# A change to a kernel

A Trainium2 kernel in raw Bass. Each change is traced through the code before it is run; then its result is given, and at the end why.

## The inputs

From the reference program:

~~~python
kernel_name = 'mk_adaln_d1_jaxref_r8_09cd5b'
_drawn_inputs = setup_inputs
def setup_inputs(seed: int=0):
    np.random.seed(seed)
    _w = jnp.asarray
    def _L0_attn_setup():
        import jax, jax.numpy as jnp
        import numpy as np
        D = 128
        key = jax.random.key(seed)
        ks = jax.random.split(key, 7)
        s = 1.0 / np.sqrt(D)
        return {'x': jax.random.normal(ks[0], (4, 256, D), dtype=jnp.float32), 'Wq': jax.random.uniform(ks[1], (D, D), jnp.float32, -s, s), 'bq': jax.random.uniform(ks[2], (D,), jnp.float32, -s, s), 'Wk': jax.random.uniform(ks[3], (D, D), jnp.float32, -s, s), 'bk': jax.random.uniform(ks[4], (D,), jnp.float32, -s, s), 'Wv': jax.random.uniform(ks[5], (D, D), jnp.float32, -s, s), 'bv': jax.random.uniform(ks[6], (D,), jnp.float32, -s, s)}
    _L0_attn_in = _L0_attn_setup()
    def _L0_ffn_setup():
        import jax, jax.numpy as jnp
        import numpy as np
        EMBED_DIM = 128
        HIDDEN_DIM = 512
        NUM_EXPERTS = 8
        TOP_K = 2
        key = jax.random.key(seed)
        ks = jax.random.split(key, 4)
        std1 = float(np.sqrt(2.0 / EMBED_DIM))
        std2 = float(np.sqrt(2.0 / HIDDEN_DIM))
        x = jax.random.normal(ks[0], (1, 256, EMBED_DIM), dtype=jnp.float32)
        w_router = jax.random.normal(ks[1], (EMBED_DIM, NUM_EXPERTS), dtype=jnp.float32) * 0.02
        w1 = jax.random.normal(ks[2], (NUM_EXPERTS, EMBED_DIM, HIDDEN_DIM), dtype=jnp.float32) * std1
        b1 = jnp.zeros((NUM_EXPERTS, HIDDEN_DIM), dtype=jnp.float32)
        w2 = jax.random.normal(ks[3], (NUM_EXPERTS, HIDDEN_DIM, EMBED_DIM), dtype=jnp.float32) * std2
        b2 = jnp.zeros((NUM_EXPERTS, EMBED_DIM), dtype=jnp.float32)
        return {'x': x, 'w_router': w_router, 'w1': w1, 'b1': b1, 'w2': w2, 'b2': b2}
    _L0_ffn_in = _L0_ffn_setup()
    _L0_c = _w((lambda *s: np.random.randn(*s).astype(np.float32) * 0.05)(4, 128))
    _L0_wmod = _w((lambda *s: np.random.randn(*s).astype(np.float32) * 0.05)(128, 6 * 128) * 128 ** (-0.5))
    _d = {'L0_attn_x': _L0_attn_in['x'], 'L0_attn_Wq': _L0_attn_in['Wq'], 'L0_attn_bq': _L0_attn_in['bq'], 'L0_attn_Wk': _L0_attn_in['Wk'], 'L0_attn_bk': _L0_attn_in['bk'], 'L0_attn_Wv': _L0_attn_in['Wv'], 'L0_attn_bv': _L0_attn_in['bv'], 'L0_ffn_w_router': _L0_ffn_in['w_router'], 'L0_ffn_w1': _L0_ffn_in['w1'], 'L0_ffn_b1': _L0_ffn_in['b1'], 'L0_ffn_w2': _L0_ffn_in['w2'], 'L0_ffn_b2': _L0_ffn_in['b2'], 'L0_c': _L0_c, 'L0_wmod': _L0_wmod}
    _x0 = _d['L0_attn_x']
    _d['L0_attn_x'] = jax.random.normal(jax.random.fold_in(jax.random.key(seed), 1), (4, 1024, 128), dtype=_x0.dtype)
    del _x0
    return _d
def setup_inputs(seed=0):
    import zlib
    import numpy as np
    out = dict(_drawn_inputs(seed))
    spreads = {'L0_ffn_b1': (0.0, 0.8), 'L0_ffn_b2': (0.0, 0.8)}
    factors = {'L0_attn_bq': 3.924, 'L0_attn_bk': 8.0, 'L0_attn_bv': 3.66}
    for name, (base, spread) in spreads.items():
        noise = np.random.default_rng([zlib.crc32(name.encode()), seed]).standard_normal(out[name].shape)
        drawn = base * np.exp(spread * noise) if base else spread * noise
        out[name] = jnp.asarray(drawn.astype(out[name].dtype))
    for name, factor in factors.items():
        out[name] = (out[name] * factor).astype(out[name].dtype)
    return out
~~~

## The kernel

This version passes the check below. Parts that the changes do not touch are left out, as marked.

~~~python
from contextlib import ExitStack
import concourse.bass as bass
from concourse import mybir
ALU = mybir.AluOpType
ACT = mybir.ActivationFunctionType
AX = mybir.AxisListType
F32 = mybir.dt.float32
F32R = mybir.dt.float32r
I32 = mybir.dt.int32
U32 = mybir.dt.uint32
P = 128
D = 128
B = 4
SEQ = 1024
TPB = SEQ // P
NT = B * TPB
GQ = 4
NG = NT // GQ
E = 8
HID = 512
HB = HID // P
TOPK = 2
HALVES = 2
HT = NT // HALVES
TILES = (HT * P * TOPK + E * (P - 1)) // P
TILES += TILES % 2
ROW = D + 2
PAIRS = NT * P * TOPK
NSLOT = HALVES * TILES * P
EPS = 1e-5
THR = HT
ROUNDS_A = {2: ("P", 0), 3: ("P", 2), 4: ("P", 3), 5: ("P", 4), 6: ("P", 5), 7: ("P", 7)}
ROUNDS_B = {0: ("G", 2), 1: ("G", 0), 2: ("P", 1), 3: ("G", 1), 4: ("G", 2), 5: ("G", 0), 6: ("P", 6), 7: ("G", 1)}
MODS = {(0, "a"): 0, (0, "b"): 1, (1, "a"): 2, (1, "b"): 3}
TAIL = {NT + 1: (None, ("G", NG - 2, 0)), NT + 2: (None, ("G", NG - 1, 0)),
        NT + 3: (("G", NG - 2, 1), ("G", NG - 2, 2)), NT + 4: (("G", NG - 1, 1), ("G", NG - 1, 2))}
STEPS = NT + 5
ROUTE0 = HT + 8
NBUF = 4
ALL_TILES = HALVES * TILES
CHUNK = 4
NCHUNK = NT // CHUNK
def rounds_of(i, where):
    if i > NT:
        return TAIL[i]["ab".index(where)]
    if where == "a" and i == ROUTE0 + 2:
        return ("R", 0, 0)
    if (i, where) in MODS:
        return ("M", MODS[i, where], 0)
    r = (ROUNDS_A if where == "a" else ROUNDS_B).get(i % TPB)
    if r is None:
        return None
    kind, n = r
    if kind == "P":
        b = i // TPB + 1
        return ("P", b, n) if b < B else None
    last = {0: 9, 1: 11, 2: 12}[n]
    if (i - last) % GQ or i < last:
        return None
    return ("G", (i - last) // GQ, n)
def parts_of(i):
    if i == NT + 1:
        return [(NG - 1, n) for n in range(4)]
    return [((i - 5) // GQ, (i - 5) % GQ)] if 5 <= i <= NT else []
def all_rounds():
    order = [("P", 0, n) for n in range(8)]
    for i in range(STEPS):
        order += [r for r in (rounds_of(i, "a"), rounds_of(i, "b")) if r]
    return order + [("R", 1, 0)]
def schedule():
    order = [("attend", i) for i in range(NT + 3)]
    order += [("tile", -1), ("tile", 0), ("attend", NT + 3), ("tile", 1), ("tile", 2), ("attend", NT + 4)]
    for t in range(3, ALL_TILES + 1):
        order.append(("tile", t))
        if t % 2 and 5 <= t < 5 + 2 * ROUTE_STAGES:
            order.append(("route", (t - 5) // 2))
        n, rest = divmod(t - TILES - 8, 6)
        if rest == 0 and 0 <= n < NCHUNK // HALVES:
            order.append(("chunk", n))
    return order + [("chunk", n) for n in range(NCHUNK // HALVES, NCHUNK)]
ROUTE_STAGES = 7
def build(nc, x, Wq, bq, Wk, bk, Wv, bv, w_router, w1, b1, w2, b2, c, wmod, out):
    NTH = {r: n for n, r in enumerate(all_rounds())}
    ORDER = schedule()
    with ExitStack() as ctx:
        def sb(name, shape, dt=F32):
            return ctx.enter_context(nc.sbuf_tensor(name, shape, dt))
        def sem(name):
            return ctx.enter_context(nc.semaphore(name))
        ps_s = ctx.enter_context(nc.psum_tensor("ps_s", [P, 2, SEQ], F32))
        ps_t = ctx.enter_context(nc.psum_tensor("ps_t", [P, TPB, P], F32))
        ps_o = ctx.enter_context(nc.psum_tensor("ps_o", [P, GQ * P], F32))
        ps_m = ctx.enter_context(nc.psum_tensor("ps_m", [P, GQ * P], F32))
        ident = sb("ident", [P, P])
        before = sb("before", [P, P])
# ... lines 96 to 101 left out
        x_sb = sb("x_sb", [P, NT, D])
# ... lines 103 to 111 left out
        mod_b = sb("mod_b", [P, B, 3, D])
# ... lines 113 to 129 left out
        v_sb = sb("v_sb", [P, 2, TPB, D])
        nmax = sb("nmax", [P, NT])
        rsum = sb("rsum", [P, NT])
        rinv = sb("rinv", [P, NT])
        probs = sb("probs", [P, 2, SEQ])
        pT = sb("pT", [P, 2, TPB, GQ * P])
# ... lines 136 to 140 left out
        h2 = sb("h2", [P, NT, ROW])
# ... lines 142 to 149 left out
        top_w = sb("top_w", [P, NT, 8])
# ... lines 151 to 163 left out
        slot_i = sb("slot_i", [P, HALVES, TOPK, HT], I32)
# ... lines 165 to 177 left out
        yy = pT[:, 1].rearrange("p a b -> p (a b)").rearrange("p (n t kd) -> p n t kd", n=4, t=CHUNK)
# ... lines 179 to 181 left out
        slots_dram = nc.dram_tensor("slots", (NSLOT, ROW), F32, kind="Internal").ap()
        y_dram = nc.dram_tensor("pairs", (PAIRS + NSLOT, D), F32, kind="Internal").ap()
        S = {n: sem(n) for n in (
            "ident_ready w_loaded x_loaded c_loaded wmod_loaded w1_loaded w2_loaded bias_loaded "
            "mod_mm mod_ready c_exp_ready c_silu_ready wT_mm wT_hi_ready wT_lo_ready "
            "var1_ready rstd1_ready var2_ready rstd2_ready z1_ready dve_chain pool_chain act_chain "
            "m_filled m_freed h_hi_ready h_lo_ready qk_hi qk_lo v_ready "
            "scores max_ready exp_ready turned copied pv_part o_scaled h2_ready "
            "h2T_ready logits_ready route_sub route_exp route_hot route_slots route_tiles blank_ready "
            "slots_blank scattered_0 scattered_1 x_in_0 x_in_1 x_in_2 x_in_3 xT_mm xT_ready hid_mm tile_weights gelu_ready "
            "y_mm y_ready dst_ready y_out_0 y_out_1 y_out_2 y_out_3 y_in_0 y_in_1 y_in_2 y_in_3 combined out_done").split()}
        def s(name):
            return S[name]
        x_t = x.rearrange("b (t p) d -> p (b t) d", p=P)
        out_t = out.rearrange("b (t p) d -> p (b t) d", p=P)
        y_pairs = y_dram[0:PAIRS].rearrange("(t p k) d -> p t (k d)", p=P, k=TOPK)
        def ps_h(t):
            return ps_s[:, t % 2, 0:HID]
        def ps_x(t):
            return ps_s[:, t % 2, 512:512 + P]
        def ps_y(t):
            return ps_t[:, t % 2 * 4]
        def bank_of(r):
            kind, who, n = r
            if kind != "P" or who or n == 0:
                return ps_m[:]
            if n <= 4:
                return ps_s[:, (n - 1) // 2, (n - 1) % 2 * 512:(n - 1) % 2 * 512 + 512]
            return {5: ps_t[:, 4:8].rearrange("p a b -> p (a b)"), 6: ps_o[:],
                    7: ps_t[:, 0:4].rearrange("p a b -> p (a b)")}[n]
        def load_expert(eng, t):
            return eng.value_load(tile_i[0:1, t:t + 1], min_val=0, max_val=E - 1)
        block = ctx.enter_context(nc.Block())
        @block.sync
        def _(sp):
            for b in range(B):
                sp.dma_start(x_sb[:, b * TPB:(b + 1) * TPB], x_t[:, b * TPB:(b + 1) * TPB]).then_inc(s("x_loaded"), 16)
                if b == 0:
                    for h, w in enumerate((Wq, Wk, Wv)):
                        sp.dma_start(w_raw[:, h], w).then_inc(s("w_loaded"), 16)
                    sp.dma_start(wmod_sb, wmod.rearrange("k (j f) -> k j f", j=6)).then_inc(s("wmod_loaded"), 16)
                sp.wait_ge(s("x_loaded"), 16 * (b + 1))
            sp.dma_start(w2_sb[:], w2.rearrange("e (j p) d -> p e j d", p=P)).then_inc(s("w2_loaded"), 16)
            sp.wait_ge(s("blank_ready"), 1)
            sp.dma_start(slots_dram.rearrange("(p t) r -> p t r", p=P),
                         blank[:].rearrange("p (o r) -> p o r", o=1).to_broadcast([P, ALL_TILES, ROW])).then_inc(s("slots_blank"), 16)
            sp.dma_start(w1_sb[:], w1.rearrange("e k h -> k e h")).then_inc(s("w1_loaded"), 16)
            sp.dma_start(b2_bc[:], b2.rearrange("(o e) d -> o (e d)", o=1).to_broadcast([P, E * D])).then_inc(s("bias_loaded"), 16)
            sp.dma_start(b1_cols[:], b1.rearrange("e (j p) -> p (e j)", p=P), allow_slow_non_contiguous=True).then_inc(s("bias_loaded"), 16)
            def load_tile(t):
                if t % TILES == 0:
                    sp.wait_ge(s(f"scattered_{t // TILES}"), 16 * TOPK * HT)
                if t >= NBUF:
                    sp.wait_ge(s("xT_mm"), t - NBUF + 1)
                    sp.wait_ge(s("dst_ready"), t - NBUF + 1)
                sp.dma_start(xs[:, t % NBUF], slots_dram[t * P:(t + 1) * P]).then_inc(s(f"x_in_{t % NBUF}"), 16)
            def load_pairs(half):
                n_out = (half + 1) * TILES // NBUF
                for u in range(NBUF):
                    sp.wait_ge(s(f"y_out_{u}"), 16 * n_out)
                for n in range(4):
                    if half:
                        sp.wait_ge(s("combined"), n + 1)
                    else:
                        sp.wait_ge(s("pv_part"), NT)
                    a = half * HT + n * CHUNK
                    sp.dma_start(yy[:, n], y_pairs[:, a:a + CHUNK]).then_inc(s(f"y_in_{n}"), 16)
            def store(n):
                sp.wait_ge(s("combined"), n + 1)
                sp.dma_start(out_t[:, n * CHUNK:(n + 1) * CHUNK], x_sb[:, n * CHUNK:(n + 1) * CHUNK]).then_inc(s("out_done"), 16)
            for t in range(NBUF - 1):
                load_tile(t)
            for what, n in ORDER:
                if what == "tile" and 0 <= n < ALL_TILES - NBUF + 1:
                    load_tile(n + NBUF - 1)
                if what == "tile" and n == TILES + 4:
                    load_pairs(0)
                if what == "tile" and n > TILES + 10 and (n - TILES - 10) % 6 == 0 and (n - TILES - 10) // 6 <= 4:
                    store((n - TILES - 10) // 6 - 1)
            load_pairs(1)
            for n in range(4, NCHUNK):
                store(n)
            sp.wait_ge(s("out_done"), 16 * NCHUNK)
        @block.gpsimd
        def _(pool):
            chain = [0]
            def link(ins):
                chain[0] += 1
                ins.then_inc(s("pool_chain"), 1)
                pool.wait_ge(s("pool_chain"), chain[0])
            nc.gpsimd.memset(ident[:], 0.0).then_inc(s("pool_chain"), 1)
            nc.gpsimd.memset(before[:], 0.0).then_inc(s("pool_chain"), 1)
            nc.gpsimd.memset(ones[:], 1.0).then_inc(s("pool_chain"), 1)
            nc.gpsimd.memset(keep[:], 1.0).then_inc(s("pool_chain"), 1)
            chain[0] = 4
            pool.wait_ge(s("pool_chain"), 4)
            nc.gpsimd.affine_select(out=ident[:], in_=ident[:], compare_op=ALU.not_equal, fill=1.0, base=0,
                                    pattern=[[-1, P]], channel_multiplier=1).then_inc(s("ident_ready"), 1)
# ... lines 280 to 290 left out
            link(nc.gpsimd.memset(mhalf[:], -0.5))
            nc.gpsimd.memset(blank[:, D + 1:D + 2], -1.0).then_inc(s("blank_ready"), 1)
            def power(rstd, var):
                return nc.gpsimd.tensor_tensor(rstd, var, mhalf[:], ALU.pow)
            def rstd1_of(b, n):
                pool.wait_ge(s("var1_ready"), 2 * b + n + 1)
                power(rstd1[:, n * GQ:(n + 1) * GQ], var1[:, n * GQ:(n + 1) * GQ]).then_inc(s("rstd1_ready"), 1)
            def rstd2_of(g):
                pool.wait_ge(s("var2_ready"), g + 1)
                power(rstd2[:], var2[:]).then_inc(s("rstd2_ready"), 1)
            def h_low(b, n):
                k = 2 * b + n
                pool.wait_ge(s("h_hi_ready"), k + 1)
                nc.gpsimd.tensor_tensor(h_lo[:, n * 512:(n + 1) * 512], h_f[:], h_hi[:, n * 512:(n + 1) * 512].bitcast(F32),
                                        ALU.subtract).then_inc(s("h_lo_ready"), 1)
            def scatter(half, a, n):
                if a == 0:
                    pool.wait_ge(s("route_slots"), half + 1)
                    if half == 0:
                        pool.wait_ge(s("slots_blank"), 16)
                for t in range(a, a + n):
                    for k in range(TOPK):
                        nc.gpsimd.indirect_dma_start(
                            out=slots_dram, out_offset=bass.IndirectOffsetOnAxis(ap=slot_i[:, half, k, t:t + 1], axis=0),
                            in_=h2[:, half * HT + t], in_offset=None).then_inc(s(f"scattered_{half}"), 16)
            def attend(i):
                if i % TPB < 2 and i // TPB + 1 < B:
                    rstd1_of(i // TPB + 1, i % TPB)
                for where in "ab":
                    r = rounds_of(i, where)
                    if r and r[0] == "P" and r[2] < 2:
                        h_low(r[1], r[2])
                    if r and r[0] == "G" and r[2] == 0:
                        rstd2_of(r[1])
                if ROUTE0 + 2 <= i < ROUTE0 + 10:
                    scatter(0, 2 * (i - ROUTE0 - 2), 2)
            def send(t):
                u = t % NBUF
                pool.wait_ge(s("y_ready"), t + 1)
                nc.gpsimd.indirect_dma_start(
                    out=y_dram, out_offset=bass.IndirectOffsetOnAxis(ap=dst_i[:, u, 0:1], axis=0),
                    in_=y_sb[:, u], in_offset=None).then_inc(s(f"y_out_{u}"), 16)
            rstd1_of(0, 0)
            rstd1_of(0, 1)
            h_low(0, 0)
            h_low(0, 1)
            route_end = 5 + 2 * (ROUTE_STAGES - 1)
            for what, n in ORDER:
                if what == "attend":
                    attend(n)
                if what == "tile" and n >= 1:
                    send(n - 1)
                    if route_end + 1 <= n < route_end + 1 + HT:
                        scatter(1, n - route_end - 1, 1)
        @block.scalar
        def _(act):
            act.dma_start(cT[:], c.rearrange("b k -> k b"), allow_slow_non_contiguous=True).then_inc(s("c_loaded"), 16)
            act.dma_start(b_cols[:, 0:1], bq.rearrange("(d o) -> d o", o=1)).then_inc(s("c_loaded"), 16)
            act.dma_start(b_cols[:, 1:2], bk.rearrange("(d o) -> d o", o=1)).then_inc(s("c_loaded"), 16)
            act.dma_start(bv_bc[:], bv.rearrange("(o d) -> o d", o=1).to_broadcast([P, D])).then_inc(s("c_loaded"), 16)
            act.dma_start(wr_sb[:], w_router).then_inc(s("c_loaded"), 16)
            act.wait_ge(s("c_loaded"), 80)
            nc.scalar.activation(c_exp[:], cT[:], ACT.Exp, scale=-1.0).then_inc(s("c_exp_ready"), 1)
            act.wait_ge(s("wT_mm"), 1)
            nc.scalar.activation(wT_hi[:].rearrange("p a b -> p (a b)"), ps_o[:, 0:3 * D], ACT.Copy).then_inc(s("wT_hi_ready"), 1)
            def round_of(r):
                kind, who, n = r
                if kind == "P" and n < 2:
                    act.wait_ge(s("m_freed"), NTH[r] + 1)
                    if who >= 1:
                        act.wait_ge(s("m_filled"), NTH[("P", who - 1, 7)] + 1)
                    nc.scalar.activation(h_hi[:, n * 512:(n + 1) * 512], h_f[:], ACT.Copy).then_inc(s("h_hi_ready"), 1)
                if kind == "P" and 2 <= n < 6:
                    act.wait_ge(s("m_filled"), NTH[r] + 1)
                    t_hi = (q_hi, k_hi)[(n - 2) // 2]
                    col = (n % 2) * 512
                    nc.scalar.activation(t_hi[:, who % 2, col:col + 512], bank_of(r), ACT.Identity,
                                         bias=b_cols[:, (n - 2) // 2:(n - 2) // 2 + 1]).then_inc(s("qk_hi"), 1)
                if kind == "G" and n == 1:
                    act.wait_ge(s("m_filled"), NTH[r] + 1)
                    act.wait_ge(s("h_lo_ready"), 2 * min(B, (GQ * who + 9) // TPB + 2))
                    nc.scalar.activation(h2T[:], ps_m[:], ACT.Copy).then_inc(s("m_freed"), 1)
            def scale_output(g):
                act.wait_ge(s("pv_part"), 4 * (g + 1))
                if g >= 1:
                    act.wait_ge(s("m_filled"), NTH[("G", g - 1, 0)] + 1)
                nc.scalar.activation(oT[:], ps_o[:], ACT.Copy,
                                     scale=mod_a[:, 2, g * GQ // TPB:g * GQ // TPB + 1]).then_inc(s("o_scaled"), 1)
            def attend(i):
                if i >= 9 and (i - 9) % GQ == 0:
                    scale_output((i - 9) // GQ)
                if rounds_of(i, "a"):
                    round_of(rounds_of(i, "a"))
                if i < NT:
                    act.wait_ge(s("max_ready"), i + 1)
                    if i >= 2:
                        act.wait_ge(s("turned"), i - 1)
                    nc.scalar.activation(probs[:, i % 2], ps_s[:, i % 2], ACT.Exp, bias=nmax[:, i:i + 1],
                                         accum_out=rsum[:, i:i + 1]).then_inc(s("exp_ready"), 1)
                if 1 <= i <= NT:
                    j = i - 1
                    act.wait_ge(s("turned"), j + 1)
                    if j // GQ >= 2 and j % GQ == 0:
                        act.wait_ge(s("pv_part"), 4 * (j // GQ - 1))
                    q = j % GQ
                    nc.scalar.activation(pT[:, j // GQ % 2, :, q * P:(q + 1) * P], ps_t[:], ACT.Copy).then_inc(s("copied"), 1)
                if i == NT + 1:
                    scale_last()
                if rounds_of(i, "b"):
                    round_of(rounds_of(i, "b"))
                if i == ROUTE0:
                    route_exp(0)
            def scale_last():
                scale_output(NG - 1)
            def route_exp(half):
                act.wait_ge(s("route_sub"), half + 1)
                nc.scalar.activation(r_exp[:], r_sub[:], ACT.Exp).then_inc(s("route_exp"), 1)
            def tile(t):
                if 0 <= t < ALL_TILES:
                    act.wait_ge(s("tile_weights"), t + 1)
                    act.wait_ge(s("hid_mm"), t + 1)
                    if t >= 2:
                        act.wait_ge(s("y_mm"), t - 1)
                    for j in range(HB):
                        ins = nc.scalar.activation(gT[:, t % 2, j * P:(j + 1) * P], ps_h(t)[:, j * P:(j + 1) * P],
                                                   ACT.Gelu_apprx_tanh, bias=b1_t[:, t % 2, j:j + 1])
                    ins.then_inc(s("gelu_ready"), 1)
            for n in range(8):
                round_of(("P", 0, n))
            for what, n in ORDER:
                if what == "attend":
                    attend(n)
                if what == "tile":
                    tile(n)
                if what == "route" and n == 1:
                    route_exp(1)
        @block.vector
        def _(dve):
            chain = [0]
            def link(ins):
                chain[0] += 1
                ins.then_inc(s("dve_chain"), 1)
                dve.wait_ge(s("dve_chain"), chain[0])
# ... lines 434 to 460 left out
            def clamp(g, sgn):
                link(nc.vector.tensor_scalar(sgn, g, 0.0, 2.0, ALU.is_ge, ALU.mult))
                link(nc.vector.scalar_tensor_tensor(g, g, -1.0, g, ALU.mult, ALU.max))
                link(nc.vector.tensor_scalar(g, g, 0.25, None, ALU.max))
                nc.vector.scalar_tensor_tensor(g, sgn, -1.0, g, ALU.add, ALU.mult).then_inc(s("mod_ready"), 1)
# ... lines 466 to 486 left out
            def round_of(r):
                kind, who, n = r
                if kind == "P" and n < 2:
                    dve.wait_ge(s("m_filled"), NTH[r] + 1)
                    if 2 * who + n >= 1:
                        dve.wait_ge(s("h_lo_ready"), 2 * who + n)
                    if who >= 1 and n == 0 and ("G", 2 * who - 5, 2) in NTH:
                        dve.wait_ge(s("m_filled"), NTH[("G", 2 * who - 5, 2)] + 1)
                    nc.vector.tensor_scalar(h_f[:], bank_of(r), mod_a[:, 1, who:who + 1], mod_a[:, 0, who:who + 1],
                                            ALU.mult, ALU.add).then_inc(s("m_freed"), 1)
                if kind == "P" and 2 <= n < 6:
                    dve.wait_ge(s("qk_hi"), 4 * who + n - 1)
                    w = (n - 2) // 2
                    t_hi, t_lo = ((q_hi, q_lo), (k_hi, k_lo))[w]
                    col = (n % 2) * 512
                    nc.vector.scalar_tensor_tensor(t_lo[:, who % 2, col:col + 512], bank_of(r), b_cols[:, w:w + 1],
                                                   t_hi[:, who % 2, col:col + 512].bitcast(F32),
                                                   ALU.add, ALU.subtract).then_inc(s("m_freed"), 1)
                if kind == "P" and n >= 6:
                    dve.wait_ge(s("m_filled"), NTH[r] + 1)
                    a = (n - 6) * GQ
                    nc.vector.tensor_tensor(v_sb[:, who % 2, a:a + GQ], bank_of(r).rearrange("p (a b) -> p a b", a=GQ),
                                            bv_bc[:].rearrange("p (o d) -> p o d", o=1).to_broadcast([P, GQ, D]),
                                            ALU.add).then_inc(s("m_freed"), 1)
                if kind == "R":
                    dve.wait_ge(s("m_filled"), NTH[r] + 1)
                    m = ps_m[:, 0:2 * HT * E].rearrange("p (w t e) -> p w t e", w=2, e=E)
                    nc.vector.tensor_copy(pos[:], m[:, 0])
                    nc.vector.tensor_copy(totals[:], m[:, 1].rearrange("p t e -> p e t")).then_inc(s("m_freed"), 1)
                    dve.wait_ge(s("m_freed"), NTH[r] + 1)
                if kind == "M":
                    dve.wait_ge(s("m_filled"), NTH[r] + 1)
                    m = ps_m[:, 0:3 * D].rearrange("p (j f) -> p j f", j=3)
                    nc.vector.tensor_copy(mod_b[:, who, 0], m[:, 0])
                    nc.vector.tensor_scalar(mod_b[:, who, 1], m[:, 1], 1.0, None, ALU.add)
                    nc.vector.tensor_copy(mod_b[:, who, 2], m[:, 2]).then_inc(s("m_freed"), 1)
                    dve.wait_ge(s("m_freed"), NTH[r] + 1)
                    clamp(mod_b[:, who, 2], sgn_b[:])
                    dve.wait_ge(s("mod_ready"), 2 + who)
                if kind == "G" and n == 0:
                    a = who * GQ
                    link(nc.vector.reciprocal(rinv[:, a:a + GQ], rsum[:, a:a + GQ]))
                    dve.wait_ge(s("m_filled"), NTH[r] + 1)
                    for t in range(a, a + GQ):
                        ins = nc.vector.scalar_tensor_tensor(x_sb[:, t], ps_m[:, (t - a) * P:(t - a + 1) * P], rinv[:, t:t + 1],
                                                             x_sb[:, t], ALU.mult, ALU.add)
                    ins.then_inc(s("m_freed"), 1)
                    dve.wait_ge(s("m_freed"), NTH[r] + 1)
                    for t in range(a, a + GQ):
                        ins = nc.vector.bn_stats(stats[:, t - a], x_sb[:, t])
# ... lines 537 to 541 left out
                    link(ins)
                    nc.vector.tensor_scalar(var2[:], mv2[:, :, 1], EPS, None, ALU.add).then_inc(s("var2_ready"), 1)
                if kind == "G" and n == 2:
                    dve.wait_ge(s("m_filled"), NTH[r] + 1)
# ... lines 546 to 548 left out
            def bc_t(ap):
                return ap.rearrange("p (t o) -> p t o", o=1).to_broadcast([P, HT, E])
# ... lines 551 to 594 left out
                    nc.vector.tensor_copy(slot_i[:, half], slot_f[:]).then_inc(s("route_slots"), 1)
# ... lines 596 to 603 left out
            def attend(i):
                if i < NT:
                    dve.wait_ge(s("scores"), i + 1)
                    nc.vector.tensor_reduce(nmax[:, i:i + 1], ps_s[:, i % 2], AX.X, ALU.max, negate=True).then_inc(s("max_ready"), 1)
                if i % TPB in (1, 2) and i // TPB + 1 < B:
                    ln1_rows(i // TPB + 1, i % TPB - 1)
                if rounds_of(i, "a"):
                    round_of(rounds_of(i, "a"))
                if i % TPB < 2 and i // TPB + 1 < B:
                    ln1_stats(i // TPB + 1, i % TPB)
                before_last = rounds_of(i - 1, "b") if i else None
                if before_last and before_last[0] == "G" and before_last[2] == 0:
                    ln2_rows(before_last[1])
                if rounds_of(i, "b"):
                    round_of(rounds_of(i, "b"))
                if ROUTE0 <= i < ROUTE0 + 3:
                    for stage in ((0, 1), (2,), (3, 4, 5, 6))[i - ROUTE0]:
                        route(0, stage)
            expert = {}
            def tile(t):
                if t == -1:
                    dve.wait_ge(s("bias_loaded"), 32)
                    dve.wait_ge(s("w1_loaded"), 16)
                if t + 1 < ALL_TILES:
                    v, w = (t + 1) % 2, (t + 1) % NBUF
                    dve.wait_ge(s("xT_mm"), t + 2)
                    if t >= 1:
                        dve.wait_ge(s("hid_mm"), t)
                    nc.vector.tensor_copy(xT[:, v], ps_x(t + 1)).then_inc(s("xT_ready"), 1)
                    nc.vector.tensor_scalar(dst_f[:, t + 1:t + 2], xs[:, w, D + 1:D + 2], tile_e[:, t + 1:t + 2],
                                            xs[:, w, D:D + 1], ALU.is_equal, ALU.add).then_inc(s("dst_ready"), 1)
                if t + 1 < ALL_TILES:
                    e = expert[t + 1] = load_expert(dve, t + 1)
                    nc.vector.tensor_copy(w1_t[:, v], w1_sb[:].rearrange("p e h -> p (e h)")[:, bass.ds(e * HID, HID)])
                    if t >= 1:
                        dve.wait_ge(s("gelu_ready"), t)
                    nc.vector.tensor_copy(b1_t[:, v], b1_cols[:, bass.ds(e * HB, HB)]).then_inc(s("tile_weights"), 1)
                if t >= 1:
                    u = (t - 1) % NBUF
                    dve.wait_ge(s("dst_ready"), t)
                    if t - 1 >= NBUF:
                        dve.wait_ge(s(f"y_out_{u}"), 16 * ((t - 1) // NBUF))
                    nc.vector.tensor_tensor(dst_i[:, u], dst_f[:, t - 1:t], trash[:, t - 1:t], ALU.min)
                    dve.wait_ge(s("y_mm"), t)
                    nc.vector.tensor_tensor(y_sb[:, u], ps_y(t - 1), b2_bc[:, bass.ds(expert.pop(t - 1) * D, D)],
                                            ALU.add).then_inc(s("y_ready"), 1)
            def chunk(n):
                a = n * CHUNK
                dve.wait_ge(s(f"y_in_{n % 4}"), 16 * (n // 4 + 1))
                yc = yy[:, n % 4]
                for t in range(CHUNK):
                    ins = nc.vector.tensor_scalar(yc[:, t, 0:D], yc[:, t, 0:D], top_w[:, a + t, 0:1], None, ALU.mult)
                link(ins)
                for t in range(CHUNK):
                    ins = nc.vector.scalar_tensor_tensor(yc[:, t, 0:D], yc[:, t, D:2 * D], top_w[:, a + t, 1:2], yc[:, t, 0:D], ALU.mult, ALU.add)
                link(ins)
                link(nc.vector.tensor_tensor(yc[:, :, 0:D], yc[:, :, 0:D], mod_b[:, a // TPB, 2:3].to_broadcast([P, CHUNK, D]), ALU.mult))
                nc.vector.tensor_tensor(x_sb[:, a:a + CHUNK], x_sb[:, a:a + CHUNK], yc[:, :, 0:D], ALU.add).then_inc(s("combined"), 1)
            for n in range(8):
                round_of(("P", 0, n))
            for what, n in ORDER:
                if what == "attend":
                    attend(n)
                if what == "tile":
                    tile(n)
                if what == "route":
                    if n == 3:
                        round_of(("R", 1, 0))
                    route(1, n)
                if what == "chunk":
                    chunk(n)
        @block.tensor
        def _(pe):
            def product3(o, l_hi, l_lo, r_hi, r_lo, first=True, last=True):
                nc.tensor.matmul(o, l_hi, r_hi, start=first, stop=False)
                nc.tensor.matmul(o, l_hi, r_lo, start=False, stop=False)
                return nc.tensor.matmul(o, l_lo, r_hi, start=False, stop=last)
# ... lines 681 to 690 left out
            def round_of(r):
                kind, who, n = r
                if NTH[r] >= 8:
                    pe.wait_ge(s("m_freed"), NTH[r])
                bank = bank_of(r)
                if kind == "P" and n < 2:
                    pe.wait_ge(s("z1_ready"), 2 * who + n + 1)
                    for t in range(GQ):
                        ins = nc.tensor.transpose(bank[:, t * P:(t + 1) * P], h2[:, who * TPB + n * GQ + t, 0:D], ident[:])
                if kind == "P" and 2 <= n < 6:
                    if n == 2:
                        pe.wait_ge(s("h_lo_ready"), 2 * who + 2)
                        if who == 0:
                            pe.wait_ge(s("wT_lo_ready"), 1)
                            pe.wait_ge(s("mod_ready"), 1)
                    w, col = (n - 2) // 2, (n % 2) * 512
                    ins = product3(bank, wT_hi[:, w], wT_lo[:, w], h_hi[:, col:col + 512], h_lo[:, col:col + 512])
                if kind == "P" and n >= 6:
                    for t in range(GQ):
                        a = ((n - 6) * GQ + t) * P
                        ins = product3(bank[:, t * P:(t + 1) * P], h_hi[:, a:a + P], h_lo[:, a:a + P], wT_hi[:, 2], wT_lo[:, 2])
                if kind == "R":
                    pe.wait_ge(s("route_hot"), who + 1)
                    m = hot2[:].rearrange("p t e -> p (t e)")
                    nc.tensor.matmul(ps_m[:, 0:HT * E], before[:], m, start=True, stop=True)
                    ins = nc.tensor.matmul(ps_m[:, HT * E:2 * HT * E], ones[:], m, start=True, stop=True)
                if kind == "M":
                    ins = nc.tensor.matmul(ps_m[:, 0:3 * D], c_rep[:, who], wmod_sb[:, 3:6].rearrange("p a b -> p (a b)"), start=True, stop=True)
                if kind == "G" and n == 0:
                    pe.wait_ge(s("o_scaled"), who + 1)
                    for t in range(GQ):
                        ins = nc.tensor.transpose(ps_m[:, t * P:(t + 1) * P], oT[:, t * P:(t + 1) * P], ident[:])
                if kind == "G" and n == 1:
                    pe.wait_ge(s("h2_ready"), who + 1)
                    for t in range(GQ):
                        ins = nc.tensor.transpose(ps_m[:, t * P:(t + 1) * P], h2[:, who * GQ + t, 0:D], ident[:])
                if kind == "G" and n == 2:
                    for t in range(GQ):
                        ins = nc.tensor.matmul(ps_m[:, t * E:(t + 1) * E], h2T[:, t * P:(t + 1) * P], wr_sb[:], start=True, stop=True)
                ins.then_inc(s("m_filled"), 1)
            def attend(i):
                if i < NT:
                    b = i // TPB
                    if i >= 2:
                        pe.wait_ge(s("exp_ready"), i - 1)
                    if i % TPB == 0:
                        pe.wait_ge(s("m_freed"), NTH[("P", b, 5 if b else 7)] + 1)
                    q = (i % TPB) * P
                    for half in range(2):
                        ins = product3(ps_s[:, i % 2, half * 512:(half + 1) * 512], q_hi[:, b % 2, q:q + P], q_lo[:, b % 2, q:q + P],
                                       k_hi[:, b % 2, half * 512:(half + 1) * 512], k_lo[:, b % 2, half * 512:(half + 1) * 512])
                    ins.then_inc(s("scores"), 1)
                if rounds_of(i, "a"):
                    round_of(rounds_of(i, "a"))
                for g, part in parts_of(i):
                    if part == 0:
                        pe.wait_ge(s("copied"), GQ * (g + 1))
                        pe.wait_ge(s("m_freed"), NTH[("P", g * GQ // TPB, 7)] + 1)
                        if g >= 1:
                            pe.wait_ge(s("o_scaled"), g)
                    for kb in (2 * part, 2 * part + 1):
                        ins = nc.tensor.matmul(ps_o[:], v_sb[:, g * GQ // TPB % 2, kb], pT[:, g % 2, kb], start=(kb == 0), stop=(kb == TPB - 1))
                    ins.then_inc(s("pv_part"), 1)
                if 1 <= i <= NT:
                    j = i - 1
                    pe.wait_ge(s("exp_ready"), j + 1)
                    if j >= 1:
                        pe.wait_ge(s("copied"), j)
                    for kb in range(TPB):
                        ins = nc.tensor.transpose(ps_t[:, kb], probs[:, j % 2, kb * P:(kb + 1) * P], ident[:])
                    ins.then_inc(s("turned"), 1)
                if rounds_of(i, "b"):
                    round_of(rounds_of(i, "b"))
            expert = {}
            def tile(t):
                if t + 1 < ALL_TILES:
                    v = (t + 1) % NBUF
# ... lines 768 to 811 left out
_INS = ['L0_attn_x', 'L0_attn_Wq', 'L0_attn_bq', 'L0_attn_Wk', 'L0_attn_bk', 'L0_attn_Wv', 'L0_attn_bv',
        'L0_ffn_w_router', 'L0_ffn_w1', 'L0_ffn_b1', 'L0_ffn_w2', 'L0_ffn_b2', 'L0_c', 'L0_wmod']
def kernel(**inputs):
# ... lines 815 to 820 left out
    for name in _INS:
        a = _np.ascontiguousarray(inputs[name])
        arrays[f"in_{name}_dram"] = a
        args.append(nc.dram_tensor(f"in_{name}_dram", a.shape, _mybir.dt.from_np(a.dtype), kind="ExternalInput").ap())
    args.append(nc.dram_tensor("out_dram", (B, SEQ, D), F32, kind="ExternalOutput").ap())
# ... lines 826 to 829 left out
~~~

## The check

Each version is built for the chip and then run in the instruction-level simulator with its race detector on. The run must end, and the outputs must be finite and agree with the reference within bounds. A version can fail by a data race, a semaphore race, a deadlock, NaN or inf, wrong values, a read of memory that it has not written, or a refusal by the build. The simulator fills memory that was never written with NaN and refuses most reads of bytes that still belong to an earlier tile.

## Change 1, to the kernel above

~~~diff
--- before.py
+++ after.py
@@ -29,21 +29,28 @@
 NSLOT = HALVES * TILES * P
 EPS = 1e-5
 THR = HT
-ROUNDS_A = {2: ("P", 0), 3: ("P", 2), 4: ("P", 3), 5: ("P", 4), 6: ("P", 5), 7: ("P", 7)}
-ROUNDS_B = {0: ("G", 2), 1: ("G", 0), 2: ("P", 1), 3: ("G", 1), 4: ("G", 2), 5: ("G", 0), 6: ("P", 6), 7: ("G", 1)}
+ROUNDS_A = {0: ("P", 7), 2: ("G", 2), 3: ("P", 1), 4: ("P", 2), 5: ("P", 4), 6: ("P", 5), 7: ("P", 6)}
+ROUNDS_B = {1: ("G", 1), 2: ("P", 0), 3: ("G", 0), 4: ("P", 3), 5: ("G", 1), 6: ("G", 2), 7: ("G", 0)}
+G_STEP = {0: 7, 1: 9, 2: 10}
 MODS = {(0, "a"): 0, (0, "b"): 1, (1, "a"): 2, (1, "b"): 3}
-TAIL = {NT + 1: (None, ("G", NG - 2, 0)), NT + 2: (None, ("G", NG - 1, 0)),
-        NT + 3: (("G", NG - 2, 1), ("G", NG - 2, 2)), NT + 4: (("G", NG - 1, 1), ("G", NG - 1, 2))}
-STEPS = NT + 5
-ROUTE0 = HT + 8
+TAIL = {NT + 1: (("G", NG - 2, 1), ("G", NG - 1, 0)), NT + 2: (("G", NG - 2, 2), ("G", NG - 1, 1)),
+        NT + 3: (("G", NG - 1, 2), None)}
+STEPS = NT + 4
+ROUTE0 = GQ * (NG // 2 - 1) + G_STEP[2]
 NBUF = 4
 ALL_TILES = HALVES * TILES
 CHUNK = 4
 NCHUNK = NT // CHUNK
+ROUTE_STAGES = 7
+ROUTE1 = 3
+SCATTERS = HT * TOPK
+SCATTER0 = (ROUTE0 + 3, 5)
+SCATTER1 = ROUTE1 + ROUTE_STAGES
+SCATTER1_TILES = TILES - NBUF + 1 - SCATTER1
 def rounds_of(i, where):
     if i > NT:
         return TAIL[i]["ab".index(where)]
-    if where == "a" and i == ROUTE0 + 2:
+    if where == "b" and i == ROUTE0 + 2:
         return ("R", 0, 0)
     if (i, where) in MODS:
         return ("M", MODS[i, where], 0)
@@ -52,33 +59,31 @@
         return None
     kind, n = r
     if kind == "P":
-        b = i // TPB + 1
-        return ("P", b, n) if b < B else None
-    last = {0: 9, 1: 11, 2: 12}[n]
-    if (i - last) % GQ or i < last:
-        return None
-    return ("G", (i - last) // GQ, n)
+        b = i // TPB + (0 if n == 7 else 1)
+        return ("P", b, n) if 1 <= b < B else None
+    first = i - G_STEP[n]
+    return ("G", first // GQ, n) if first >= 0 and first % GQ == 0 else None
 def parts_of(i):
-    if i == NT + 1:
-        return [(NG - 1, n) for n in range(4)]
-    return [((i - 5) // GQ, (i - 5) % GQ)] if 5 <= i <= NT else []
+    if i >= NT - 1:
+        return {NT - 1: [(NG - 1, 0), (NG - 1, 1)], NT: [(NG - 1, 2)], NT + 1: [(NG - 1, 3)]}.get(i, [])
+    g, n = divmod(i - GQ - 1, GQ)
+    return [(g, 2 * n), (g, 2 * n + 1)] if g >= 0 and n < 2 else []
 def all_rounds():
     order = [("P", 0, n) for n in range(8)]
     for i in range(STEPS):
         order += [r for r in (rounds_of(i, "a"), rounds_of(i, "b")) if r]
     return order + [("R", 1, 0)]
 def schedule():
-    order = [("attend", i) for i in range(NT + 3)]
-    order += [("tile", -1), ("tile", 0), ("attend", NT + 3), ("tile", 1), ("tile", 2), ("attend", NT + 4)]
+    order = [("attend", i) for i in range(NT + 2)]
+    order += [("tile", -1), ("tile", 0), ("attend", NT + 2), ("tile", 1), ("tile", 2), ("attend", NT + 3)]
     for t in range(3, ALL_TILES + 1):
         order.append(("tile", t))
-        if t % 2 and 5 <= t < 5 + 2 * ROUTE_STAGES:
-            order.append(("route", (t - 5) // 2))
-        n, rest = divmod(t - TILES - 8, 6)
-        if rest == 0 and 0 <= n < NCHUNK // HALVES:
-            order.append(("chunk", n))
-    return order + [("chunk", n) for n in range(NCHUNK // HALVES, NCHUNK)]
-ROUTE_STAGES = 7
+        if ROUTE1 <= t < ROUTE1 + ROUTE_STAGES:
+            order.append(("route", t - ROUTE1))
+        n, rest = divmod(t - TILES - 8, 2)
+        if rest == 0 and 0 <= n < HT:
+            order.append(("combine", (n, 1)))
+    return order + [("combine", (a, CHUNK)) for a in range(HT, NT, CHUNK)]
 def build(nc, x, Wq, bq, Wk, bk, Wv, bv, w_router, w1, b1, w2, b2, c, wmod, out):
     NTH = {r: n for n, r in enumerate(all_rounds())}
     ORDER = schedule()
@@ -189,7 +194,7 @@
             "scores max_ready exp_ready turned copied pv_part o_scaled h2_ready "
             "h2T_ready logits_ready route_sub route_exp route_hot route_slots route_tiles blank_ready "
             "slots_blank scattered_0 scattered_1 x_in_0 x_in_1 x_in_2 x_in_3 xT_mm xT_ready hid_mm tile_weights gelu_ready "
-            "y_mm y_ready dst_ready y_out_0 y_out_1 y_out_2 y_out_3 y_in_0 y_in_1 y_in_2 y_in_3 combined out_done").split()}
+            "y_mm y_ready dst_ready y_out_0 y_out_1 y_out_2 y_out_3 y_in_0 y_in_1 y_in_2 y_in_3 weighed combined out_done").split()}
         def s(name):
             return S[name]
         x_t = x.rearrange("b (t p) d -> p (b t) d", p=P)
@@ -241,13 +246,13 @@
                     sp.wait_ge(s(f"y_out_{u}"), 16 * n_out)
                 for n in range(4):
                     if half:
-                        sp.wait_ge(s("combined"), n + 1)
+                        sp.wait_ge(s("combined"), CHUNK * (n + 1))
                     else:
                         sp.wait_ge(s("pv_part"), NT)
                     a = half * HT + n * CHUNK
                     sp.dma_start(yy[:, n], y_pairs[:, a:a + CHUNK]).then_inc(s(f"y_in_{n}"), 16)
             def store(n):
-                sp.wait_ge(s("combined"), n + 1)
+                sp.wait_ge(s("combined"), CHUNK * (n + 1) if n < NCHUNK // HALVES else HT + n + 1 - NCHUNK // HALVES)
                 sp.dma_start(out_t[:, n * CHUNK:(n + 1) * CHUNK], x_sb[:, n * CHUNK:(n + 1) * CHUNK]).then_inc(s("out_done"), 16)
             for t in range(NBUF - 1):
                 load_tile(t)
@@ -256,10 +261,10 @@
                     load_tile(n + NBUF - 1)
                 if what == "tile" and n == TILES + 4:
                     load_pairs(0)
-                if what == "tile" and n > TILES + 10 and (n - TILES - 10) % 6 == 0 and (n - TILES - 10) // 6 <= 4:
-                    store((n - TILES - 10) // 6 - 1)
+                if what == "combine" and n[0] < HT and n[0] % CHUNK == CHUNK - 1:
+                    store(n[0] // CHUNK)
             load_pairs(1)
-            for n in range(4, NCHUNK):
+            for n in range(NCHUNK // HALVES, NCHUNK):
                 store(n)
             sp.wait_ge(s("out_done"), 16 * NCHUNK)
         @block.gpsimd
@@ -304,16 +309,18 @@
                 nc.gpsimd.tensor_tensor(h_lo[:, n * 512:(n + 1) * 512], h_f[:], h_hi[:, n * 512:(n + 1) * 512].bitcast(F32),
                                         ALU.subtract).then_inc(s("h_lo_ready"), 1)
             def scatter(half, a, n):
-                if a == 0:
-                    pool.wait_ge(s("route_slots"), half + 1)
-                    if half == 0:
-                        pool.wait_ge(s("slots_blank"), 16)
-                for t in range(a, a + n):
-                    for k in range(TOPK):
-                        nc.gpsimd.indirect_dma_start(
-                            out=slots_dram, out_offset=bass.IndirectOffsetOnAxis(ap=slot_i[:, half, k, t:t + 1], axis=0),
-                            in_=h2[:, half * HT + t], in_offset=None).then_inc(s(f"scattered_{half}"), 16)
+                for m in range(a, min(a + n, SCATTERS)):
+                    if m == 0:
+                        pool.wait_ge(s("route_slots"), half + 1)
+                        if half == 0:
+                            pool.wait_ge(s("slots_blank"), 16)
+                    t, k = divmod(m, TOPK)
+                    nc.gpsimd.indirect_dma_start(
+                        out=slots_dram, out_offset=bass.IndirectOffsetOnAxis(ap=slot_i[:, half, k, t:t + 1], axis=0),
+                        in_=h2[:, half * HT + t], in_offset=None).then_inc(s(f"scattered_{half}"), 16)
             def attend(i):
+                if i >= SCATTER0[0]:
+                    scatter(0, SCATTER0[1] * (i - SCATTER0[0]), SCATTER0[1])
                 if i % TPB < 2 and i // TPB + 1 < B:
                     rstd1_of(i // TPB + 1, i % TPB)
                 for where in "ab":
@@ -322,8 +329,6 @@
                         h_low(r[1], r[2])
                     if r and r[0] == "G" and r[2] == 0:
                         rstd2_of(r[1])
-                if ROUTE0 + 2 <= i < ROUTE0 + 10:
-                    scatter(0, 2 * (i - ROUTE0 - 2), 2)
             def send(t):
                 u = t % NBUF
                 pool.wait_ge(s("y_ready"), t + 1)
@@ -334,14 +339,14 @@
             rstd1_of(0, 1)
             h_low(0, 0)
             h_low(0, 1)
-            route_end = 5 + 2 * (ROUTE_STAGES - 1)
             for what, n in ORDER:
                 if what == "attend":
                     attend(n)
                 if what == "tile" and n >= 1:
                     send(n - 1)
-                    if route_end + 1 <= n < route_end + 1 + HT:
-                        scatter(1, n - route_end - 1, 1)
+                    if SCATTER1 <= n < SCATTER1 + SCATTER1_TILES:
+                        a, z = ((n - SCATTER1 + m) * SCATTERS // SCATTER1_TILES for m in (0, 1))
+                        scatter(1, a, z - a)
         @block.scalar
         def _(act):
             act.dma_start(cT[:], c.rearrange("b k -> k b"), allow_slow_non_contiguous=True).then_inc(s("c_loaded"), 16)
@@ -368,7 +373,7 @@
                                          bias=b_cols[:, (n - 2) // 2:(n - 2) // 2 + 1]).then_inc(s("qk_hi"), 1)
                 if kind == "G" and n == 1:
                     act.wait_ge(s("m_filled"), NTH[r] + 1)
-                    act.wait_ge(s("h_lo_ready"), 2 * min(B, (GQ * who + 9) // TPB + 2))
+                    act.wait_ge(s("h_lo_ready"), 2 * min(B, (who + 1) // 2 + 2))
                     nc.scalar.activation(h2T[:], ps_m[:], ACT.Copy).then_inc(s("m_freed"), 1)
             def scale_output(g):
                 act.wait_ge(s("pv_part"), 4 * (g + 1))
@@ -377,8 +382,8 @@
                 nc.scalar.activation(oT[:], ps_o[:], ACT.Copy,
                                      scale=mod_a[:, 2, g * GQ // TPB:g * GQ // TPB + 1]).then_inc(s("o_scaled"), 1)
             def attend(i):
-                if i >= 9 and (i - 9) % GQ == 0:
-                    scale_output((i - 9) // GQ)
+                if i >= G_STEP[0] and (i - G_STEP[0]) % GQ == 0 and i < NT:
+                    scale_output((i - G_STEP[0]) // GQ)
                 if rounds_of(i, "a"):
                     round_of(rounds_of(i, "a"))
                 if i < NT:
@@ -415,6 +420,15 @@
                         ins = nc.scalar.activation(gT[:, t % 2, j * P:(j + 1) * P], ps_h(t)[:, j * P:(j + 1) * P],
                                                    ACT.Gelu_apprx_tanh, bias=b1_t[:, t % 2, j:j + 1])
                     ins.then_inc(s("gelu_ready"), 1)
+            def weigh(a, n):
+                c = a // CHUNK
+                if a % CHUNK == 0:
+                    act.wait_ge(s(f"y_in_{c % 4}"), 16 * (c // 4 + 1))
+                for t in range(a, a + n):
+                    for k in range(TOPK):
+                        y = yy[:, c % 4, t % CHUNK, k * D:(k + 1) * D]
+                        ins = nc.scalar.activation(y, y, ACT.Copy, scale=top_w[:, t, k:k + 1])
+                ins.then_inc(s("weighed"), 1)
             for n in range(8):
                 round_of(("P", 0, n))
             for what, n in ORDER:
@@ -424,6 +438,8 @@
                     tile(n)
                 if what == "route" and n == 1:
                     route_exp(1)
+                if what == "combine":
+                    weigh(*n)
         @block.vector
         def _(dve):
             chain = [0]
@@ -490,8 +506,8 @@
                     dve.wait_ge(s("m_filled"), NTH[r] + 1)
                     if 2 * who + n >= 1:
                         dve.wait_ge(s("h_lo_ready"), 2 * who + n)
-                    if who >= 1 and n == 0 and ("G", 2 * who - 5, 2) in NTH:
-                        dve.wait_ge(s("m_filled"), NTH[("G", 2 * who - 5, 2)] + 1)
+                    if n == 0 and who >= 2:
+                        dve.wait_ge(s("m_filled"), NTH[("G", 2 * who - 4, 2)] + 1)
                     nc.vector.tensor_scalar(h_f[:], bank_of(r), mod_a[:, 1, who:who + 1], mod_a[:, 0, who:who + 1],
                                             ALU.mult, ALU.add).then_inc(s("m_freed"), 1)
                 if kind == "P" and 2 <= n < 6:
@@ -525,6 +541,7 @@
                     dve.wait_ge(s("mod_ready"), 2 + who)
                 if kind == "G" and n == 0:
                     a = who * GQ
+                    dve.wait_ge(s("exp_ready"), a + GQ)
                     link(nc.vector.reciprocal(rinv[:, a:a + GQ], rsum[:, a:a + GQ]))
                     dve.wait_ge(s("m_filled"), NTH[r] + 1)
                     for t in range(a, a + GQ):
@@ -647,18 +664,14 @@
                     dve.wait_ge(s("y_mm"), t)
                     nc.vector.tensor_tensor(y_sb[:, u], ps_y(t - 1), b2_bc[:, bass.ds(expert.pop(t - 1) * D, D)],
                                             ALU.add).then_inc(s("y_ready"), 1)
-            def chunk(n):
-                a = n * CHUNK
-                dve.wait_ge(s(f"y_in_{n % 4}"), 16 * (n // 4 + 1))
-                yc = yy[:, n % 4]
-                for t in range(CHUNK):
-                    ins = nc.vector.tensor_scalar(yc[:, t, 0:D], yc[:, t, 0:D], top_w[:, a + t, 0:1], None, ALU.mult)
-                link(ins)
-                for t in range(CHUNK):
-                    ins = nc.vector.scalar_tensor_tensor(yc[:, t, 0:D], yc[:, t, D:2 * D], top_w[:, a + t, 1:2], yc[:, t, 0:D], ALU.mult, ALU.add)
-                link(ins)
-                link(nc.vector.tensor_tensor(yc[:, :, 0:D], yc[:, :, 0:D], mod_b[:, a // TPB, 2:3].to_broadcast([P, CHUNK, D]), ALU.mult))
-                nc.vector.tensor_tensor(x_sb[:, a:a + CHUNK], x_sb[:, a:a + CHUNK], yc[:, :, 0:D], ALU.add).then_inc(s("combined"), 1)
+            combines = [0]
+            def combine(a, n):
+                combines[0] += 1
+                dve.wait_ge(s("weighed"), combines[0])
+                yc = yy[:, a // CHUNK % 4, a % CHUNK:a % CHUNK + n]
+                link(nc.vector.tensor_tensor(yc[:, :, 0:D], yc[:, :, 0:D], yc[:, :, D:2 * D], ALU.add))
+                link(nc.vector.tensor_tensor(yc[:, :, 0:D], yc[:, :, 0:D], mod_b[:, a // TPB, 2:3].to_broadcast([P, n, D]), ALU.mult))
+                nc.vector.tensor_tensor(x_sb[:, a:a + n], x_sb[:, a:a + n], yc[:, :, 0:D], ALU.add).then_inc(s("combined"), 1)
             for n in range(8):
                 round_of(("P", 0, n))
             for what, n in ORDER:
@@ -670,8 +683,8 @@
                     if n == 3:
                         round_of(("R", 1, 0))
                     route(1, n)
-                if what == "chunk":
-                    chunk(n)
+                if what == "combine":
+                    combine(*n)
         @block.tensor
         def _(pe):
             def product3(o, l_hi, l_lo, r_hi, r_lo, first=True, last=True):
@@ -744,12 +757,20 @@
                     round_of(rounds_of(i, "a"))
                 for g, part in parts_of(i):
                     if part == 0:
-                        pe.wait_ge(s("copied"), GQ * (g + 1))
                         pe.wait_ge(s("m_freed"), NTH[("P", g * GQ // TPB, 7)] + 1)
                         if g >= 1:
                             pe.wait_ge(s("o_scaled"), g)
-                    for kb in (2 * part, 2 * part + 1):
-                        ins = nc.tensor.matmul(ps_o[:], v_sb[:, g * GQ // TPB % 2, kb], pT[:, g % 2, kb], start=(kb == 0), stop=(kb == TPB - 1))
+                    v = v_sb[:, g * GQ // TPB % 2]
+                    if g < NG - 1:
+                        if part == 0:
+                            pe.wait_ge(s("copied"), GQ * (g + 1))
+                        for kb in (2 * part, 2 * part + 1):
+                            ins = nc.tensor.matmul(ps_o[:], v[:, kb], pT[:, g % 2, kb], start=(kb == 0), stop=(kb == TPB - 1))
+                    else:
+                        pe.wait_ge(s("copied"), GQ * g + part + 1)
+                        q = slice(part * P, (part + 1) * P)
+                        for kb in range(TPB):
+                            ins = nc.tensor.matmul(ps_o[:, q], v[:, kb], pT[:, g % 2, kb, q], start=(kb == 0), stop=(kb == TPB - 1))
                     ins.then_inc(s("pv_part"), 1)
                 if 1 <= i <= NT:
                     j = i - 1
~~~

### Trace

1. Hunks in order.
- Constants: round tables, `G_STEP`, `TAIL`, `STEPS`, `ROUTE0`, `ROUTE1`, `SCATTER*`.
- `rounds_of` and `parts_of`: the ps_m round order and PV placement.
- `schedule`: one fewer attend, routes on every tile, `combine` items in place of `chunk`.
- Semaphores: `weighed` is new.
- SP: `combined` thresholds and the place of stores.
- Pool: scatter by flat index m.
- ACT: `h_lo_ready` threshold, `scale_output` step, new `weigh`.
- DVE: wait before h_f, new `exp_ready` wait, `combine`.
- PE: the last group's PV by 128-column slices of ps_o.

2. Numbers: NT=32, NG=8, TILES=(4096+1016)//128=39, rounded to 40, and ALL_TILES=80. ROUTE0=4·3+10=22, SCATTER0=(25,5), SCATTER1=10, SCATTER1_TILES=27.

3. Does every round occur once?
- G0 falls at 7,11,…,31 (g 0..6), and `TAIL` gives g 7 at 33b.
- G1 falls at 9,…,29 (0..5), then 33a and 34b.
- G2 falls at 10,…,30 (0..5), then 34a and 35a.
- For batch b≥1: P0 at 8(b-1)+2, P1 at +3, P2 and P3 at +4, P4 +5, P5 +6, P6 +7, P7 at 8b.
- M sits at steps 0 and 1, where P7 gives b=0 and G gives a negative `first`, so nothing is displaced.
- R0 is at 24b, a slot that `ROUNDS_B` lacks; P(3,7) keeps 24a.

All are present, and NTH is built from the same function.

4. ps_m has one owner at a time: PE waits `m_freed >= NTH[r]` and each round frees once. The a and b order is shared by PE, ACT and DVE.

5. `h_lo_ready` protects h_f against the h2T write, which suggests shared bytes; the declarations are left out. G1(0) at 9 follows P(1,1) at 3 and precedes P(2,0) at 10b: need 4, and the formula gives 2·2. G1(1) at 13: P(2,1) was at 11, need 6, gives 2·3. G1(2) at 17 gives 6 and P(3) starts at 18. G1(3) at 21 gives 8. Conversely, P(2,0) at 10b waits for G2(0) at 10a, and P(3,0) at 18b for G2(2) at 18a. The counts are exact both ways. In the tail, G1(7) at 34b writes h2T after `m_filled` of its own round, which PE issues after G2(6).

6. h_hi and the buffers with two slots. h_hi for who=2 at 10 waits for P(1,7) at 8. q/k slot 0 is rewritten at 12..14, after batch 0 scores end at 7. v_sb slot 0 is rewritten at 15 and 16, after PV of g=1 at 9 and 10. The writer waits on `m_filled`, and the Trainium skill's TensorE page says matmuls complete in program order, so the earlier reads are over.

7. PV: g runs at 5+4g and 6+4g; g=0 at 5 needs copied 4, reached in ACT attend 4. `scale_output(0)` at 7 needs pv_part 4 from PE step 6. g=1 at 9 needs o_scaled 1, given at 7. Could ACT step 7 and PE step 6 wait on each other? PE step 6 needs only copied 4 and `m_freed` of 5a, both earlier. `scale_output(6)` is at 31; `i < NT` bars 35, and `scale_last` at 33 does group 7. G0 at the b slot follows each scale.

8. Last group: parts 0 and 1 at 31 need copied 29 and 30 (transposed at 29, 30). Part 2 at 32 needs 31, from step 31. Part 3 at 33 needs 32, from ACT step 32. All are available. pT slot 7%2=1 matches. Does `start=(kb == 0)` on a later slice harm an earlier one? The skill's PSUM page says start clears bits over the bank and leaves data; each slice has finished all eight kb before the next starts, so sums survive. ACT reads ps_o only after pv_part 32.

9. rsum: `reciprocal` at 7 reads tiles 0..3; the new wait `exp_ready >= a + GQ` orders it. ln2_rows still runs at the next attend, since each G0 is in a b slot (3, 7, or 33); PE's h2_ready wait at 9 finds it done at 8, and for g 7 DVE does it in 34 before b.

10. Route half 0: G2(3) is at 22b, before DVE `route(0, 0)` and 1 in the same attend. Stage 2 is at 23, R0 at 24b, and stages 3..6 follow it. ACT `route_exp(0)` ends attend 22. The order holds; the bodies are left out.

11. Scatter 0: i=25 issues m 0..4, i=31 issues 30 and 31, later ranges are empty: 32 DMAs, 512, as `load_tile(0)` expects. It now ends earlier, so xs may load before attention ends. Does xs overlap a live buffer? Its declaration is left out, and no printed line shows an overlap. Its load carries no such guard, unlike yy with `pv_part`.

12. Route half 1: `tile` 3..9 carry stages 0..6; G2(7) at attend 35 comes before tile 3. `route_exp(1)` on ACT waits for route_sub 2, after DVE's tile 3 or 4, with nothing later needed. PE's placement of R(1) is left out. Scatter 1: n=10 gives a=0, z=1; n=36 gives z=27·32//27=32. `load_tile(40)` comes at n=37. Pool at 36 waits only for y_ready 36, so no cycle appears.

13. Tiles start after attend 33. PE has by then waited for exp_ready 32 (step 32) and copied 32 (part 3), so ps_s and ps_t are free. Attends 34 and 35 use ps_m only. Pool computes `rstd2_of(7)` in attend 33.

14. Combine: t=48,50,…,78 give a=0..15, then four chunks of 4. `weigh` waits y_in 16 at a=0,4,8,12 and 32 at 16,20,24,28. Each call increments `weighed` once and `combine` waits for its own ordinal, 1..20. yy is [P,4,4,256], so y is [128,128]; scale is a [P,1] pointer, legal for ACT. Only the last of the ACTIVATEs increments; the skill's PSUM page calls ScalarE a strict FIFO. The new cross-engine read of top_w: DVE's route writes precede the y_ready increments, then send, y_out, load_pairs and y_in lead to ACT, so it is ordered.

15. DVE `combine` sums the two halves, multiplies by mod_b (broadcast [P,n,D], n=1 or 4), each through `link`, then adds to x_sb: the former algebra. Half-0 stores wait 4,8,12,16; half-1 stores 17..20; load_pairs(1) slot n waits 4(n+1), which covers its ACT and DVE users. SP at t=54 stalls in store(0) with tile 57 already requested, while DVE needs tile 55 there, so no deadlock follows.

16. The forecast is a pass. The riskiest new access is ACT's in-place scaling of yy with top_w, closed by the y_in wait and `weighed`. The remaining doubt is an unseen alias exposed by earlier xs loads, or an unseen PE line tied to the old schedule.

Verdict before the run: it passes the check (chance of passing: 85 in 100).

### Result

The version passed the check.

## Why change 1 passed

A near version failed with a data race:

~~~text
RaceCondition: Single-core race (core 0)
READ(rsum) without proper synchronization with prior op WRITE(rsum) which is Activation instruction #107, but this READ is only synchronized with Activation instructions through #106.
Prior Instruction I-1198 : ACT Activation wait:S[turned]>=30 out=[dt.float32@probs_set+1024:[[2048, 128], [1, 1024]], dt.float32@rsum_set+31:[[32, 128], [1, 1]]] in=[dt.float32@ps_s_set+1024:[[2048, 128], [1, 1024]], dt.float32@nmax_set+31:[[32, 128], [1, 1]], 1, 0] func=ActivationFunctionType.Exp  update:S[exp_ready]++1
[cut]
~~~

From that version to this one:

~~~diff
--- before.py
+++ after.py
@@ -542,4 +542,5 @@
                 if kind == "G" and n == 0:
                     a = who * GQ
+                    dve.wait_ge(s("exp_ready"), a + GQ)
                     link(nc.vector.reciprocal(rinv[:, a:a + GQ], rsum[:, a:a + GQ]))
                     dve.wait_ge(s("m_filled"), NTH[r] + 1)
~~~

The weakest point is the last group's read of `rsum`. `TAIL` now puts ("G", NG - 1, 0) at step 33 instead of 34. In `attend`, DVE has no `scores` wait for i >= NT, and `reciprocal` precedes that round's own `m_filled` wait. The newest printed ordering DVE holds is `m_filled` of G0(6) at 31b. PE filled it after waiting `exp_ready` 31 for the transposes of tile 30. That says nothing about tile 31.

The message fits this exactly: the unsynchronised write is `rsum_set+31`, the Exp waiting `turned` >= 30, and the read is covered only through #106, not #107. The printed part of the message does not show the reading instruction, but the only printed read of `rsum` is the `reciprocal`, only group 7 reads column 31, and the added wait stands directly before it. The one differing line, `dve.wait_ge(s("exp_ready"), a + GQ)`, demands 32 there and closes the race.

For groups 0 to 6 the read falls at step a + 7. The `scores` wait there already implies `exp_ready` of at least a + 6. In the kernel before the change, G0(6) stood at 33b. PE filled it after step 32's `exp_ready` 32 wait, so DVE's `m_filled` wait protected the group 7 read at 34.

The deciding rule, that a cross-engine read needs a wait covering the producer, comes from the message and the synchronization design of the code.

The trace in hindsight. The forecast was right. Step 9 decided it by quoting `exp_ready >= a + GQ`, but it worked only group 0 ("`reciprocal` at 7 reads tiles 0..3"), where the `scores` wait already gives order. It never reached group 7 at 33b, the one group that needs the line, and step 16 ranked the `weigh` access as riskiest instead. No step's conclusion is false, but the "needs only" of step 7 leaves out PE's `exp_ready` wait of 5 in attend 6, which ACT meets in attend 4. Steps 5, 10, 11 and 12 leaned on left-out declarations or bodies: the h_f and h2T sharing, the route stages, the `xs` placement and PE's R(1). The pass settles for the simulator that none of these fails there. A chip run is not run.

To carry over. When a software-pipelined schedule moves a consumer round one step earlier, recount for the last group which wait on the consuming engine still covers the last producer, because steps past the loop bound drop the per-step waits that protected the earlier groups.
